# A change to a kernel

A Trainium2 kernel in raw Bass. Each change is traced through the code before it is run; then its result is given, and at the end why.

## The inputs

From the reference program:

~~~python
kernel_name = 'mk_dlrm_tower_d1_rec_r8_28bdd8'
~~~

The reference program's inputs, by name, type and shape:

~~~text
r_dense_t: float32 [512, 256]
ids: int32 [512, 26]
tbl_0: float32 [1250, 64]
tbl_1: float32 [12500, 64]
tbl_2: float32 [12500, 64]
tbl_3: float32 [1250, 64]
tbl_4: float32 [12500, 64]
tbl_5: float32 [1250, 64]
tbl_6: float32 [1250, 64]
tbl_7: float32 [1000, 64]
tbl_8: float32 [1250, 64]
tbl_9: float32 [1250, 64]
tbl_10: float32 [1000, 64]
tbl_11: float32 [1250, 64]
tbl_12: float32 [1250, 64]
tbl_13: float32 [1000, 64]
tbl_14: float32 [1000, 64]
tbl_15: float32 [125000, 64]
tbl_16: float32 [125000, 64]
tbl_17: float32 [1000, 64]
tbl_18: float32 [12500, 64]
tbl_19: float32 [1250, 64]
tbl_20: float32 [1250, 64]
tbl_21: float32 [1000, 64]
tbl_22: float32 [125000, 64]
tbl_23: float32 [12500, 64]
tbl_24: float32 [12500, 64]
tbl_25: float32 [1000, 64]
W_top1: float32 [768, 512]
b_top1: float32 [512]
W_top2: float32 [512, 256]
b_top2: float32 [256]
W_top3: float32 [256, 1]
L0_rec_Wd: float32 [128, 256]
L0_rec_gd: float32 [128]
L0_rec_bd: float32 [128]
L0_rec_Ws: float32 [128, 64]
L0_rec_gs: float32 [128]
L0_rec_bs: float32 [128]
L0_rec_Wsi: float32 [32, 26]
L0_rec_gsi: float32 [32]
L0_rec_bsi: float32 [32]
L0_rec_Wl: float32 [512, 528]
L0_rec_gl: float32 [512]
L0_rec_bl: float32 [512]
~~~

## The kernel

This version passes the check below. Parts that the changes do not touch are left out, as marked.

~~~python
from contextlib import ExitStack
import numpy as np
import concourse.bass as bass
from concourse import mybir
ALU = mybir.AluOpType
ACT = mybir.ActivationFunctionType
AX_X = mybir.AxisListType.X
F32 = mybir.dt.float32
BF16 = mybir.dt.bfloat16
I32 = mybir.dt.int32
P = 128
EPS = 1e-5
B = 512
NF = 26
D = 64
E = 128
PR = 32
DENSE = 256
OUT = 512
KEPT = 384
H1 = 512
H2 = 256
GROUP = 128
NG = B // GROUP
TILES = GROUP * NF // P
PAIRS = TILES // 2
HALF = TILES // 2
QS = 16
QUARTERS = GROUP // QS
ITEMS = PR + 2
SLOTS = QS // 2
NZ = GROUP // 2
KC = PR // 8
ROW_ONE, ROW_S, ROW_XS = 32, 64, 96
ROWS_X = ROW_XS + 1
def span(tile):
    k = tile % HALF
    return P * k // NF, (P * k + P - 1) // NF
SPANS = [span(k)[1] - span(k)[0] + 1 for k in range(HALF)]
AT = [sum(SPANS[:k]) for k in range(HALF)]
NSPAN = sum(SPANS)
# ... lines 42 to 50 left out
LAST_PAIR = [((QS * NF * (q + 1) - 1) // P) // 2 for q in range(QUARTERS)]
FIRST_TILE = [QS * NF * q // P for q in range(QUARTERS)]
STEPS = NG * PAIRS
T_AHEAD, U_AHEAD = 3, 2
NORM_LAG, GRAM_LAG, COPY_LAG = 1, 2, 3
def due(step, lag):
    g, j = divmod(step - lag, PAIRS)
    return [(g, q) for q in range(QUARTERS) if LAST_PAIR[q] == j and 0 <= g < NG]
def gram_entry(p, k):
    i, c = p % PR, 4 * k + p // PR
    return None if i == c else (i, c) if i > c else (PR - 1 - i, PR - 1 - c)
STACKING = 16 * 2 * (2 * 4 + 2)
NTU, NPY = 3, 3
def wait_if_any(eng, semaphore, value):
    if value > 0:
        eng.wait_ge(semaphore, value)
def dlrm_tower(nc, t):
    ctx = ExitStack()
    with ctx:
        def sb(name, shape, dt=F32):
            return ctx.enter_context(nc.sbuf_tensor(name, shape, dt))
        def pb(name, shape):
            return ctx.enter_context(nc.psum_tensor(name, shape, F32))
        def sem(name):
            return ctx.enter_context(nc.semaphore(name))
# ... lines 76 to 88 left out
        y_r = sb("y_r", [P, QUARTERS, QS])
        T = sb("T", [P, GROUP, ITEMS])
        gram = sb("gram", [2 * PR, 2, ITEMS, NZ])
        zn = sb("zn", [P, KC, 2, NZ])
        zr = sb("zr", [P, KC, 2, NZ])
        zx = sb("zx", [P, 2, NZ])
        f_bn = sb("f_bn", [P, 6])
        f_mv = sb("f_mv", [P, 2])
        f_sd = sb("f_sd", [P, 1])
        f_r = sb("f_r", [P, 1])
        znorm = sb("znorm", [P, KEPT])
        zT = sb("zT", [P, KEPT // P, GROUP])
        h1 = sb("h1", [P, H1 // P, GROUP])
        h2 = sb("h2", [P, H2 // P, GROUP])
        y_row = sb("y_row", [1, B])
        wbd = sb("wbd", [P, NSPAN, PR])
        proj_w = sb("proj_w", [P, P + 2 * E])
        ident = proj_w[:, 0:P]
# ... lines 107 to 124 left out
        denseT = sb("denseT", [P, DENSE // P, B])
# ... lines 126 to 131 left out
        xs = sb("xs", [P, NG, 2, NZ])
        wl = sb("wl", [P, KC, OUT])
        wlx = sb("wlx", [PR, OUT])
        wl5 = sb("wl5", [P, OUT])
# ... lines 136 to 143 left out
        glbl = sb("glbl", [P, 2, KEPT // P])
        w1 = sb("w1", [P, (KEPT + DENSE) // P, H1])
        b1 = sb("b1", [P, H1 // P])
        w2 = sb("w2", [P, H1 // P, H2])
        b2 = sb("b2", [P, H2 // P])
        w3 = sb("w3", [P, H2 // P])
        ones = sb("ones", [P, 9])
        eps = sb("eps", [P, 1])
        warm = sb("warm", [P, 1])
        TU = [pb(f"tu{i}", [P, 512]) for i in range(NTU)]
        PY = [pb(f"py{i}", [P, QS, PR]) for i in range(NPY)]
        PZ = pb("pz", [P, 512])
        PZv = PZ[:, 0:SLOTS * ITEMS].rearrange("p (b c) -> p b c", c=ITEMS)
        PF = pb("pf", [P, 512])
# ... lines 158 to 165 left out
        consts_ready = sem("consts_ready")
# ... lines 167 to 170 left out
        f_done = sem("f_done")
        tz_done = sem("tz_done")
        m1_done = sem("m1_done")
        m2_done = sem("m2_done")
        m3_done = sem("m3_done")
# ... lines 176 to 187 left out
        gram_ready = sem("gram_ready")
        f_sd_ready = sem("f_sd_ready")
        zT_ready = sem("zT_ready")
        h1_ready = sem("h1_ready")
        h2_ready = sem("h2_ready")
        y_ready = sem("y_ready")
# ... lines 194 to 197 left out
        zx_xs_ready = sem("zx_xs_ready")
# ... lines 199 to 214 left out
        f_bn_ready = sem("f_bn_ready")
        f_mv_ready = sem("f_mv_ready")
        f_r_ready = sem("f_r_ready")
        znorm_ready = sem("znorm_ready")
        stacked = sem("stacked")
        turned = sem("turned")
        merged = sem("merged")
        stored = sem("stored")
        block = ctx.enter_context(nc.Block())
        @block.sync
        def _(sp):
            sp.dma_start(index_parts[:, :], t["index_parts"]).then_inc(l_ids, 16)
            sp.dma_start(proj_w[:, :], t["proj_w"]).then_inc(l_proj, 16)
            sp.dma_start(bias9[:, 0:E], t["bs"].partition_broadcast(9)).then_inc(l_nine, 16)
            sp.dma_start(sel9[:, :, :], t["sel9"]).then_inc(l_nine, 16)
            sp.wait_ge(gathered[0], 32)
            for dst, src in ((wl, "wl"), (wlx, "wlx"), (gb, "gb"), (sel, "sel"), (gbsi, "gbsi"), (mask, "mask"),
                             (glbl, "glbl"), (w1, "w1"), (b1, "b1"), (w2, "w2"), (b2, "b2"), (w3, "w3")):
                sp.dma_start(dst[tuple(slice(None) for _ in dst.shape)], t[src]).then_inc(l_late, 16)
            def stack(g, samples):
                sp.wait_ge(gram_ready, g * QUARTERS + samples.stop // SLOTS)
                wait_if_any(sp, f_done, g)
                for h in range(2):
                    of = gram[PR * h:PR * h + PR, g % 2, :, samples]
                    for r in range(4):
                        sp.dma_start(zn[PR * r:PR * r + PR, :, h, samples], of[:, r:PR // 2:4, :]).then_inc(stacked, 16)
                        sp.dma_start(zr[PR * r:PR * r + PR, :, h, samples],
                                     of[:, PR - 1 - r:PR // 2 - 1:-4, :]).then_inc(stacked, 16)
                    sp.dma_start(zx[0:PR, h, samples], of[:, PR, :]).then_inc(stacked, 16)
                    sp.dma_start(zx[ROW_S:ROW_S + PR, h, samples], of[:, PR + 1, :]).then_inc(stacked, 16)
            sp.wait_ge(consts_ready, 7)
            for g in range(NG):
                stack(g, slice(0, NZ))
            sp.wait_ge(y_ready, NG)
            sp.dma_start(t["out"].rearrange("b one -> one b"), y_row[:, :]).then_inc(stored, 16)
            sp.wait_ge(stored, 16)
        @block.gpsimd
        def _(pool):
            pool.memset(eps[:, :], EPS).then_inc(consts_ready, 1)
            pool.memset(ones[:, :], 1.0).then_inc(consts_ready, 1)
            pool.wait_ge(l_ids, 16)
            def gather(tiles):
                for k in tiles:
                    pool.indirect_dma_start(
                        emb[:, k, :], None, t["tables"],
                        bass.IndirectOffsetOnAxis(ap=rows_at[:, k // HALF, k % HALF:k % HALF + 1], axis=0),
                    ).then_inc(gathered[k // 2], 16)
            pool.tensor_tensor(rows_at[:, :, :], ids.rearrange("p (h k) -> p h k", k=HALF),
                               bases.unsqueeze(1).to_broadcast([P, NG * TILES // HALF, HALF]),
                               ALU.add).then_inc(rows_ready, 1)
            pool.wait_ge(rows_ready, 1)
            gather(range(HALF))
            pool.memset(T[:, :, PR + 1:PR + 2], 1.0).then_inc(consts_ready, 1)
            pool.memset(fold[:, :, :], 0.0).then_inc(consts_ready, 1)
            pool.memset(foldx[:, :], 0.0).then_inc(consts_ready, 1)
            pool.memset(zx[:, :, :], 0.0).then_inc(consts_ready, 1)
            pool.wait_ge(consts_ready, 6)
            pool.memset(zx[ROW_ONE:ROW_ONE + 1, :, :], 1.0).then_inc(consts_ready, 1)
            pool.wait_ge(consts_ready, 7)
            gather(range(HALF, NG * TILES))
        @block.tensor
        def _(pe):
            def transposes(g, j):
                pe.wait_ge(gathered[g * PAIRS + j], 32)
                wait_if_any(pe, proj_ready, g * PAIRS + j + 1 - NTU)
                pe.transpose(TU[(PAIRS * g + j) % NTU][:, 0:P], emb[:, g * TILES + 2 * j:g * TILES + 2 * j + 2, :].rearrange("p t d -> p (t d)"),
                             ident).then_inc(t_done, 1)
            def project(g, j):
                pe.wait_ge(embT_ready, g * PAIRS + j + 1)
                pe.matmul(TU[(PAIRS * g + j) % NTU][:, P:P + 2 * E], embT[:, j, :], proj_w[:, P:],
                          start=True, stop=True).then_inc(u_done, 1)
            def combine(g, j):
                pe.wait_ge(proj_ready, g * PAIRS + j + 1)
                for tile in (2 * j, 2 * j + 1):
                    if g == 0 and tile < HALF:
                        pe.wait_ge(wbd_ready, tile + 1)
                    for q, col, n, at in pieces(tile):
                        if tile == FIRST_TILE[q]:
                            wait_if_any(pe, T_ready, g * QUARTERS + q + 1 - NPY)
                            pe.matmul(PY[(QUARTERS * g + q) % NPY][:, :, :].rearrange("p b c -> p (b c)"), bias_l[:, :],
                                      bias_r[:, :, :].rearrange("p b c -> p (b c)"),
                                      start=True, stop=False, skip_group_check=True)
                        mm = pe.matmul(PY[(QUARTERS * g + q) % NPY][:, :, :].rearrange("p b c -> p (b c)")[:, col:col + n],
                                       proj[:, j, tile % 2, :],
                                       wbd[:, :, :].rearrange("p b c -> p (b c)")[:, at:at + n],
                                       start=False, stop=col + n == QS * PR, skip_group_check=True)
                mm.then_inc(y_done, 1)
            def gram_products(g, q):
                pe.wait_ge(T_ready, g * QUARTERS + q + 1)
                if q == 0:
                    pe.wait_ge(xcol_ready, g + 1)
                wait_if_any(pe, gram_ready, g * QUARTERS + q)
                for s in range(QS):
                    h, b = s % 2, s // 2
                    of = T[:, QS * q + s, 0:ITEMS]
                    mm = pe.matmul(PZ[PR * h:PR * h + PR, ITEMS * b:ITEMS * (b + 1)], of[:, 0:PR], of,
                                   start=True, stop=True)
                mm.then_inc(z_done, 1)
            def flat_layer(g, chunks):
                for k in chunks:
                    if k == 0:
                        pe.wait_ge(merged, g + 1)
                        pe.wait_ge(zx_xs_ready, g + 1)
                        wait_if_any(pe, y_ready, g)
                        if g == 0:
                            pe.wait_ge(wl5_ready, 1)
                            pe.wait_ge(wl_ready, KC)
                    if k < KC:
                        mm = pe.matmul(PF[:, :], zn[:, k, :, :].rearrange("p h b -> p (h b)"), wl[:, k, :],
                                       start=(k == 0), stop=False)
                    else:
                        pe.matmul(PF[:, :], zx[0:ROWS_X, :, :].rearrange("p h b -> p (h b)"), wl5[0:ROWS_X, :],
                                  start=False, stop=True).then_inc(f_done, 1)
            def z_transposes(g):
                pe.wait_ge(znorm_ready, g + 1)
                for c in range(KEPT // P):
                    mm = pe.transpose(PF[:, P * c:P * c + P], znorm[:, P * c:P * c + P], ident)
                mm.then_inc(tz_done, 1)
            def mlp1(g, columns):
                pe.wait_ge(zT_ready, g + 1)
                for m in columns:
                    for n, c in enumerate((3, 4, 0, 1, 2)):
                        rhs = zT[:, c, :] if c < 3 else denseT[:, c - 3, bass.ds(g * GROUP, GROUP)]
                        mm = pe.matmul(PF[:, P * m:P * m + P], w1[:, c, P * m:P * m + P], rhs,
                                       start=(n == 0), stop=(n == 4))
                mm.then_inc(m1_done, 1)
            def mlp2(g):
                pe.wait_ge(h1_ready, g + 1)
                for m in range(H2 // P):
                    for c in range(H1 // P):
                        mm = pe.matmul(PF[:, P * m:P * m + P], w2[:, c, P * m:P * m + P], h1[:, c, :],
                                       start=(c == 0), stop=(c == H1 // P - 1))
                mm.then_inc(m2_done, 1)
            def mlp3(g):
                pe.wait_ge(h2_ready, g + 1)
                for c in range(H2 // P):
                    mm = pe.matmul(PF[0:1, 0:GROUP], w3[:, c:c + 1], h2[:, c, :],
                                   start=(c == 0), stop=(c == H2 // P - 1))
                mm.then_inc(m3_done, 1)
            def last_layers(g, since):
                if since == 8:
                    flat_layer(g, (0, 1))
                if since == 9:
                    flat_layer(g, (2, 3))
                if since == 10:
                    flat_layer(g, (4,))
                if since == 12:
                    z_transposes(g)
                if since == 14:
                    mlp1(g, (0, 1))
                if since == 15:
                    mlp1(g, (2, 3))
                if since == 17:
                    mlp2(g)
                if since == 19:
                    mlp3(g)
            def bias_sums():
                pe.wait_ge(wsi_ready, 1)
                pe.matmul(PZ[0:9, 0:PR], ones[0:NF, :], wsi_rows[0:NF, 0, :], start=True, stop=True).then_inc(sc_done, 1)
            def x_projected():
                pe.wait_ge(wd_ready, 1)
# ... lines 376 to 389 left out
            def folded_weights():
                pe.wait_ge(fold_ready, 1)
                pe.wait_ge(xs_ready, 1)
                for k in range(KC):
                    pe.matmul(PF[0:ROWS_X, :], fold[:, k, :], wl[:, k, :], start=(k == 0), stop=False)
                pe.matmul(PF[0:ROWS_X, :], foldx[:, :], wlx[:, :], start=False, stop=True).then_inc(w5_done, 1)
# ... lines 396 to 404 left out
            pe.wait_ge(bias_ready, 1)
            for pair in range(2, T_AHEAD):
                transposes(0, pair)
            for step in range(STEPS + 2 * PAIRS):
                g, j = divmod(step, PAIRS)
                if step < STEPS:
                    combine(g, j)
                if step + U_AHEAD < STEPS:
                    project(*divmod(step + U_AHEAD, PAIRS))
                if step + T_AHEAD < STEPS:
# ... lines 415 to 420 left out
                    folded_weights()
                for group, quarter in due(step, GRAM_LAG):
                    gram_products(group, quarter)
                for group in range(NG):
                    last_layers(group, step - PAIRS * (group + 1))
        @block.scalar
        def _(act):
            act.dma_start(comb_w[:, :], t["comb_w"]).then_inc(l_comb, 16)
            act.dma_start(wdT[:, :, :], t["wdT"]).then_inc(l_dense, 16)
            act.dma_start(denseT[:, :, :], t["denseT"]).then_inc(l_dense, 16)
            def embT_copy(g, j):
                act.wait_ge(t_done, g * PAIRS + j + 1)
                act.activation(embT[:, j, :], TU[(PAIRS * g + j) % NTU][:, 0:P], ACT.Copy).then_inc(embT_ready, 1)
            def u_spread(g, j):
                act.wait_ge(u_done, g * PAIRS + j + 1)
                for i in range(2):
                    a = act.activation(junk[:, i, :], TU[(PAIRS * g + j) % NTU][:, P + E * i:P + E * (i + 1)], ACT.Square,
                                       scale=float(E) ** -0.5, accum_out=u_ms[:, j, i:i + 1])
                a.then_inc(u_ms_ready, 1)
                act.wait_ge(u_ms_ready, g * PAIRS + j + 1)
                act.activation(u_sd[:, j, :], u_ms[:, j, :], ACT.Sqrt, bias=eps[:, :]).then_inc(u_sd_ready, 1)
            def y_square(g, q):
                act.wait_ge(y_done, g * PAIRS + LAST_PAIR[q] + 1)
                act.activation(ysq[:, q % 2, :, :], PY[(QUARTERS * g + q) % NPY][:, :, :], ACT.Square,
                               scale=float(PR) ** -0.5).then_inc(ysq_ready, 1)
            def y_spread(g, q):
                act.wait_ge(y_ms_ready, g * QUARTERS + q + 1)
                act.activation(y_sd[:, q, :], y_ms[:, q, :], ACT.Sqrt, bias=eps[:, :]).then_inc(y_sd_ready, 1)
            def gram_copy(g, q):
                act.wait_ge(z_done, g * QUARTERS + q + 1)
                wait_if_any(act, stacked, STACKING * (g - 1))
                act.activation(gram[:, g % 2, :, SLOTS * q:SLOTS * (q + 1)], PZv[0:2 * PR].rearrange("p b c -> p c b"),
                               ACT.Copy).then_inc(gram_ready, 1)
            def x_columns(g):
                wait_if_any(act, z_done, g * QUARTERS)
                act.activation(T[:, :, PR], xT[:, bass.ds(g * GROUP, GROUP)], ACT.Copy).then_inc(xcol_ready, 1)
            def last_layers(g, since):
                if since == 3:
                    wait_if_any(act, f_done, g)
                    act.activation(zx[ROW_XS:ROW_XS + 1, :, :].rearrange("p h b -> p (h b)"),
                                   xs[ROW_XS:ROW_XS + 1, g, :, :].rearrange("p h b -> p (h b)"),
                                   ACT.Copy).then_inc(zx_xs_ready, 1)
                if since == 11:
                    act.wait_ge(f_mv_ready, g + 1)
                    act.activation(f_sd[:, :], f_mv[:, 1:2], ACT.Sqrt, bias=eps[:, :]).then_inc(f_sd_ready, 1)
                if since == 12:
                    act.wait_ge(tz_done, g + 1)
                    for c in range(KEPT // P):
                        a = act.activation(zT[:, c, :].rearrange("p (b h) -> p h b", h=2),
                                           PF[:, P * c:P * c + P].rearrange("p (h b) -> p h b", h=2),
                                           ACT.Identity, scale=glbl[:, 0, c:c + 1], bias=glbl[:, 1, c:c + 1])
                    a.then_inc(zT_ready, 1)
                if since == 15:
                    act.wait_ge(m1_done, 2 * g + 2)
                    for m in range(H1 // P):
                        a = act.activation(h1[:, m, :], PF[:, P * m:P * m + P], ACT.Relu, bias=b1[:, m:m + 1])
                    a.then_inc(h1_ready, 1)
                if since == 18:
                    act.wait_ge(m2_done, g + 1)
                    for m in range(H2 // P):
                        a = act.activation(h2[:, m, :], PF[:, P * m:P * m + P], ACT.Relu, bias=b2[:, m:m + 1])
                    a.then_inc(h2_ready, 1)
                if since == 20:
                    act.wait_ge(m3_done, g + 1)
                    act.activation(y_row[0:1, bass.ds(g * GROUP, GROUP)], PF[0:1, 0:GROUP],
                                   ACT.Copy).then_inc(y_ready, 1)
            def x_spread():
                act.wait_ge(x_done, 1)
                for g in range(NG):
# ... lines 490 to 492 left out
                act.wait_ge(x_ms_ready, 1)
                act.activation(x_sd[:, :], x_ms[:, :], ACT.Sqrt, bias=eps[:, :]).then_inc(x_sd_ready, 1)
            def x_scaled():
                act.wait_ge(xt_done, 1)
                act.activation(xT[:, :], PF[:, :], ACT.Identity, scale=gdbd[:, 0:1],
                               bias=gdbd[:, 1:2]).then_inc(xT_ready, 1)
            act.wait_ge(consts_ready, 2)
            act.activation(warm[:, :], eps[:, :], ACT.Sqrt)
            act.wait_ge(l_comb, 16)
# ... lines 502 to 505 left out
            u_spread(0, 1)
            for pair in range(2, T_AHEAD):
                embT_copy(0, pair)
            for step in range(STEPS + 2 * PAIRS):
                g, j = divmod(step, PAIRS)
                if step == PAIRS:
                    act.wait_ge(l_late, 16 * 12)
                    act.wait_ge(consts_ready, 7)
                for group, quarter in due(step, COPY_LAG):
                    gram_copy(group, quarter)
                for group, quarter in due(step, 0):
# ... lines 517 to 527 left out
                if step == 4:
                    act.wait_ge(xs_done, 1)
                    act.activation(xs[ROW_XS:ROW_XS + 1, :, :, :].rearrange("p g h b -> p g b h"),
                                   PF[0:1, :].rearrange("p (g b h) -> p g b h", g=NG, h=2),
                                   ACT.Copy).then_inc(xs_ready, 1)
                if step == 10:
                    act.wait_ge(w5_done, 1)
                    act.activation(wl5[0:ROWS_X, :], PF[0:ROWS_X, :], ACT.Copy).then_inc(wl5_ready, 1)
                for group in range(NG):
                    last_layers(group, step - PAIRS * (group + 1))
        @block.vector
        def _(dve):
            steps = [0]
            def chain(ins):
                steps[0] += 1
                ins.then_inc(dve_setup, 1)
                dve.wait_ge(dve_setup, steps[0])
            def centre(w, m, n):
                chain(dve.tensor_reduce(m, w, AX_X, ALU.add))
                chain(dve.tensor_scalar(m, m, -1.0 / n, None, ALU.mult))
                bc = m.unsqueeze(2).to_broadcast([*w.shape]) if len(w.shape) == 3 else m.to_broadcast([*w.shape])
                return dve.tensor_tensor(w, w, bc, ALU.add)
# ... lines 550 to 562 left out
            def place(k):
                n = SPANS[k]
                dve.tensor_tensor(wbd[:, AT[k]:AT[k] + n, :], wsi_rows[:, k, :].unsqueeze(1).to_broadcast([P, n, PR]),
                                  in_span[:, AT[k]:AT[k] + n].unsqueeze(2).to_broadcast([P, n, PR]),
                                  ALU.mult).then_inc(wbd_ready, 1)
            def x_normalised():
                dve.wait_ge(x_sd_ready, 1)
                dve.reciprocal(x_r[:, :], x_sd[:, :]).then_inc(x_r_ready, 1)
                dve.wait_ge(x_r_ready, 1)
                dve.tensor_tensor(x_rows[:, :, :], PF[:, :].rearrange("p (g e) -> p g e", e=E),
                                  x_r[:, :].unsqueeze(2).to_broadcast([P, NG, E]), ALU.mult).then_inc(x_rows_ready, 1)
            def fold_weights():
                dve.wait_ge(l_late, 16 * 12)
                dve.wait_ge(consts_ready, 7)
                ga, gB, ba, bB = (gb[:, i, :] for i in range(4))
                chain(dve.tensor_tensor(gg[:, 0, :], ga, gB, ALU.mult))
                chain(dve.tensor_tensor(gg[:, 1, :], ga, bB, ALU.mult))
                chain(dve.tensor_tensor(gg[:, 2, :], gB, ba, ALU.mult))
                chain(dve.tensor_tensor(gg[:, 3, :], ba, bB, ALU.mult))
                chain(dve.tensor_tensor(fold_b[:, :, :], sel[:, 1, :, :],
                                        gg[:, 2, :].unsqueeze(2).to_broadcast([P, KC, PR]), ALU.mult))
                to = fold[:, :, ROW_S:ROW_S + PR]
                chain(dve.tensor_tensor(to, sel[:, 0, :, :], gg[:, 1, :].unsqueeze(2).to_broadcast([P, KC, PR]), ALU.mult))
                chain(dve.tensor_tensor(to, to, fold_b[:, :, :], ALU.add))
                chain(dve.tensor_scalar(fold[:, :, ROW_ONE:ROW_ONE + 1], gg[:, 3, :].unsqueeze(2), float(E), None,
                                        ALU.mult))
                chain(dve.tensor_scalar(foldx[:, 0:PR], ident[0:PR, 0:PR], gbsi[:, 0:1], None, ALU.mult))
                dve.tensor_copy(foldx[:, ROW_XS:ROW_XS + 1], gbsi[:, 1:2]).then_inc(fold_ready, 1)
            def scale_wl(k):
                dve.wait_ge(w5_done, 1)
                dve.tensor_scalar(wl[:, k, :], wl[:, k, :], gg[:, 0, k:k + 1], None, ALU.mult).then_inc(wl_ready, 1)
            def project(g, j):
                dve.wait_ge(u_sd_ready, g * PAIRS + j + 1)
                dve.reciprocal(u_r[:, j, :], u_sd[:, j, :]).then_inc(u_r_ready, 1)
                dve.wait_ge(u_r_ready, g * PAIRS + j + 1)
                for i in range(2):
                    a = dve.scalar_tensor_tensor(out=proj[:, j, i, :], in0=TU[(PAIRS * g + j) % NTU][:, P + E * i:P + E * (i + 1)],
                                                 scalar=u_r[:, j, i:i + 1], in1=gs_b,
                                                 op0=ALU.mult, op1=ALU.mult)
                a.then_inc(proj_ready, 1)
            def y_sums(g, q):
                dve.wait_ge(ysq_ready, g * QUARTERS + q + 1)
                dve.tensor_reduce(y_ms[:, q, :], ysq[:, q % 2, :, :], AX_X, ALU.add).then_inc(y_ms_ready, 1)
            def normalise(g, q):
                dve.wait_ge(y_sd_ready, g * QUARTERS + q + 1)
                dve.reciprocal(y_r[:, q, :], y_sd[:, q, :]).then_inc(y_r_ready, 1)
                dve.wait_ge(y_r_ready, g * QUARTERS + q + 1)
                dve.tensor_tensor(T[:, QS * q:QS * (q + 1), 0:PR], PY[(QUARTERS * g + q) % NPY][:, :, :],
                                  y_r[:, q, :].unsqueeze(2).to_broadcast([P, QS, PR]), ALU.mult).then_inc(T_ready, 1)
            def merge(g):
                dve.wait_ge(stacked, STACKING * (g + 1))
                flat = zr[:, :, :, :].rearrange("p k h b -> p (k h b)")
                dve.stream_shuffle(flat, flat, [PR - 1 - i for i in range(PR)]).then_inc(turned, 1)
                dve.wait_ge(turned, g + 1)
                dve.copy_predicated(zn[:, :, :, :].rearrange("p k h b -> p k (h b)"),
                                    mask[:, :].unsqueeze(2).to_broadcast([P, KC, GROUP]),
                                    zr[:, :, :, :].rearrange("p k h b -> p k (h b)")).then_inc(merged, 1)
            def last_layers(g, since):
                if since == 7:
                    merge(g)
                if since == 11:
                    dve.wait_ge(f_done, g + 1)
                    dve.bn_stats(f_bn[:, :], PF[:, :]).then_inc(f_bn_ready, 1)
                    dve.wait_ge(f_bn_ready, g + 1)
                    dve.bn_aggr(f_mv[:, :], f_bn[:, :]).then_inc(f_mv_ready, 1)
                if since == 12:
                    dve.wait_ge(f_sd_ready, g + 1)
                    dve.reciprocal(f_r[:, :], f_sd[:, :]).then_inc(f_r_ready, 1)
                    dve.wait_ge(f_r_ready, g + 1)
                    dve.tensor_scalar(znorm[:, :], PF[:, 0:KEPT], f_mv[:, 0:1], f_r[:, :],
                                      ALU.subtract, ALU.mult).then_inc(znorm_ready, 1)
            dve.wait_ge(l_proj, 16)
            centre(wsT, ws_m[:, :], E).then_inc(wsT_ready, 1)
            dve.wait_ge(l_comb, 16)
# ... lines 637 to 645 left out
            place(3)
            project(0, 1)
            x_normalised()
            for step in range(STEPS + 2 * PAIRS):
                g, j = divmod(step, PAIRS)
                for tile in (2 * step + 4, 2 * step + 5):
                    if tile < HALF:
                        place(tile)
                for group, quarter in due(step, NORM_LAG):
                    normalise(group, quarter)
                for group in range(NG):
                    if step - PAIRS * (group + 1) == 12:
                        last_layers(group, 12)
                for group, quarter in due(step, 0):
                    y_sums(group, quarter)
                if step + U_AHEAD < STEPS:
                    project(*divmod(step + U_AHEAD, PAIRS))
                if step == 6:
                    fold_weights()
                if 10 <= step < 10 + KC:
                    scale_wl(step - 10)
                for group in range(NG):
                    if step - PAIRS * (group + 1) != 12:
                        last_layers(group, step - PAIRS * (group + 1))
def layouts(inputs):
    f32 = np.float32
    a = {k: np.asarray(v) for k, v in inputs.items()}
# ... lines 673 to 686 left out
    out["comb_w"] = np.concatenate([wsi_rows.reshape(P, HALF * PR), in_span, np.tile(a["L0_rec_gs"], (P, 1)),
# ... lines 688 to 697 left out
    wl = np.zeros((P, KC, OUT), f32)
# ... lines 699 to 712 left out
    glbl = np.stack([a["L0_rec_gl"][:KEPT], a["L0_rec_bl"][:KEPT]])
    out["glbl"] = np.ascontiguousarray(glbl.reshape(2, KEPT // P, P).transpose(2, 0, 1))
    w1 = np.concatenate([a["W_top1"][:KEPT], a["W_top1"][OUT:]], axis=0)
# ... lines 716 to 721 left out
def kernel(**inputs):
# ... lines 723 to 726 left out
    t = {k[:-5]: nc.dram_tensor(k, v.shape, mybir.dt.from_np(v.dtype), kind="ExternalInput").ap()
         for k, v in arrays.items()}
    t["out"] = nc.dram_tensor("y_dram", (B, 1), F32, kind="ExternalOutput").ap()
# ... lines 730 to 733 left out
~~~

## The check

Each version is built for the chip and then run in the instruction-level simulator with its race detector on. The run must end, and the outputs must be finite and agree with the reference within bounds. A version can fail by a data race, a semaphore race, a deadlock, NaN or inf, wrong values, a read of memory that it has not written, or a refusal by the build. The simulator fills memory that was never written with NaN and refuses most reads of bytes that still belong to an earlier tile.

## Change 1, to the kernel above

~~~diff
--- before.py
+++ after.py
@@ -60,6 +60,9 @@
     i, c = p % PR, 4 * k + p // PR
     return None if i == c else (i, c) if i > c else (PR - 1 - i, PR - 1 - c)
 STACKING = 16 * 2 * (2 * 4 + 2)
+ACT_PARTS = [(1, 3)]
+DVE_PARTS = [(h, r) for h in range(2) for r in range(4) if (h, r) not in ACT_PARTS]
+EARLY = NZ // 2
 NTU, NPY = 3, 3
 def wait_if_any(eng, semaphore, value):
     if value > 0:
@@ -89,9 +92,9 @@
         y_r = sb("y_r", [P, QUARTERS, QS])
         T = sb("T", [P, GROUP, ITEMS])
         gram = sb("gram", [2 * PR, 2, ITEMS, NZ])
-        zn = sb("zn", [P, KC, 2, NZ])
-        zr = sb("zr", [P, KC, 2, NZ])
-        zx = sb("zx", [P, 2, NZ])
+        zn = [sb(f"zn{i}", [P, KC, 2, NZ]) for i in range(2)]
+        zr = [sb(f"zr{i}", [P, KC, 2, NZ]) for i in range(2)]
+        zx = [sb(f"zx{i}", [P, 2, NZ]) for i in range(2)]
         f_bn = sb("f_bn", [P, 6])
         f_mv = sb("f_mv", [P, 2])
         f_sd = sb("f_sd", [P, 1])
@@ -217,9 +220,18 @@
         f_r_ready = sem("f_r_ready")
         znorm_ready = sem("znorm_ready")
         stacked = sem("stacked")
+        late_stacked = sem("late_stacked")
         turned = sem("turned")
         merged = sem("merged")
         stored = sem("stored")
+        def f_bank(g):
+            return PF if g < NG - 1 else PY[0][:, :, :].rearrange("p b c -> p (b c)")
+        def layer1(g, m):
+            return PF[:, P * m:P * m + P] if g < NG - 1 else [*TU, PY[2][:, :, :].rearrange("p b c -> p (b c)")][m][:, 0:P]
+        def layer2(g, m):
+            return PF[:, P * m:P * m + P] if g < NG - 1 else [PF, PZ][m][:, 0:P]
+        def layer3(g):
+            return PF[0:1, 0:GROUP] if g < NG - 1 else TU[0][0:1, 0:GROUP]
         block = ctx.enter_context(nc.Block())
         @block.sync
         def _(sp):
@@ -233,18 +245,19 @@
                 sp.dma_start(dst[tuple(slice(None) for _ in dst.shape)], t[src]).then_inc(l_late, 16)
             def stack(g, samples):
                 sp.wait_ge(gram_ready, g * QUARTERS + samples.stop // SLOTS)
-                wait_if_any(sp, f_done, g)
+                wait_if_any(sp, f_done, g - 1)
                 for h in range(2):
                     of = gram[PR * h:PR * h + PR, g % 2, :, samples]
                     for r in range(4):
-                        sp.dma_start(zn[PR * r:PR * r + PR, :, h, samples], of[:, r:PR // 2:4, :]).then_inc(stacked, 16)
-                        sp.dma_start(zr[PR * r:PR * r + PR, :, h, samples],
+                        sp.dma_start(zn[g % 2][PR * r:PR * r + PR, :, h, samples], of[:, r:PR // 2:4, :]).then_inc(stacked, 16)
+                        sp.dma_start(zr[g % 2][PR * r:PR * r + PR, :, h, samples],
                                      of[:, PR - 1 - r:PR // 2 - 1:-4, :]).then_inc(stacked, 16)
-                    sp.dma_start(zx[0:PR, h, samples], of[:, PR, :]).then_inc(stacked, 16)
-                    sp.dma_start(zx[ROW_S:ROW_S + PR, h, samples], of[:, PR + 1, :]).then_inc(stacked, 16)
-            sp.wait_ge(consts_ready, 7)
-            for g in range(NG):
+                    sp.dma_start(zx[g % 2][0:PR, h, samples], of[:, PR, :]).then_inc(stacked, 16)
+                    sp.dma_start(zx[g % 2][ROW_S:ROW_S + PR, h, samples], of[:, PR + 1, :]).then_inc(stacked, 16)
+            sp.wait_ge(consts_ready, 9)
+            for g in range(NG - 1):
                 stack(g, slice(0, NZ))
+            stack(NG - 1, slice(0, EARLY))
             sp.wait_ge(y_ready, NG)
             sp.dma_start(t["out"].rearrange("b one -> one b"), y_row[:, :]).then_inc(stored, 16)
             sp.wait_ge(stored, 16)
@@ -267,10 +280,12 @@
             pool.memset(T[:, :, PR + 1:PR + 2], 1.0).then_inc(consts_ready, 1)
             pool.memset(fold[:, :, :], 0.0).then_inc(consts_ready, 1)
             pool.memset(foldx[:, :], 0.0).then_inc(consts_ready, 1)
-            pool.memset(zx[:, :, :], 0.0).then_inc(consts_ready, 1)
-            pool.wait_ge(consts_ready, 6)
-            pool.memset(zx[ROW_ONE:ROW_ONE + 1, :, :], 1.0).then_inc(consts_ready, 1)
+            for i in range(2):
+                pool.memset(zx[i][:, :, :], 0.0).then_inc(consts_ready, 1)
             pool.wait_ge(consts_ready, 7)
+            for i in range(2):
+                pool.memset(zx[i][ROW_ONE:ROW_ONE + 1, :, :], 1.0).then_inc(consts_ready, 1)
+            pool.wait_ge(consts_ready, 9)
             gather(range(HALF, NG * TILES))
         @block.tensor
         def _(pe):
@@ -315,58 +330,69 @@
                     if k == 0:
                         pe.wait_ge(merged, g + 1)
                         pe.wait_ge(zx_xs_ready, g + 1)
-                        wait_if_any(pe, y_ready, g)
+                        if g < NG - 1:
+                            wait_if_any(pe, y_ready, g)
                         if g == 0:
                             pe.wait_ge(wl5_ready, 1)
                             pe.wait_ge(wl_ready, KC)
                     if k < KC:
-                        mm = pe.matmul(PF[:, :], zn[:, k, :, :].rearrange("p h b -> p (h b)"), wl[:, k, :],
+                        mm = pe.matmul(f_bank(g)[:, :], zn[g % 2][:, k, :, :].rearrange("p h b -> p (h b)"), wl[:, k, :],
                                        start=(k == 0), stop=False)
                     else:
-                        pe.matmul(PF[:, :], zx[0:ROWS_X, :, :].rearrange("p h b -> p (h b)"), wl5[0:ROWS_X, :],
+                        pe.matmul(f_bank(g)[:, :], zx[g % 2][0:ROWS_X, :, :].rearrange("p h b -> p (h b)"), wl5[0:ROWS_X, :],
                                   start=False, stop=True).then_inc(f_done, 1)
             def z_transposes(g):
                 pe.wait_ge(znorm_ready, g + 1)
                 for c in range(KEPT // P):
-                    mm = pe.transpose(PF[:, P * c:P * c + P], znorm[:, P * c:P * c + P], ident)
+                    mm = pe.transpose(f_bank(g)[:, P * c:P * c + P], znorm[:, P * c:P * c + P], ident)
                 mm.then_inc(tz_done, 1)
-            def mlp1(g, columns):
-                pe.wait_ge(zT_ready, g + 1)
+            def mlp1(g, columns, chunks=(3, 4, 0, 1, 2)):
+                if 0 in chunks:
+                    pe.wait_ge(zT_ready, g + 1)
                 for m in columns:
-                    for n, c in enumerate((3, 4, 0, 1, 2)):
-                        rhs = zT[:, c, :] if c < 3 else denseT[:, c - 3, bass.ds(g * GROUP, GROUP)]
-                        mm = pe.matmul(PF[:, P * m:P * m + P], w1[:, c, P * m:P * m + P], rhs,
-                                       start=(n == 0), stop=(n == 4))
-                mm.then_inc(m1_done, 1)
+                    for c in chunks:
+                        rhs = zT[:, c, :] if c < 3 else denseT[:, c - 3, GROUP * g:GROUP * (g + 1)]
+                        mm = pe.matmul(layer1(g, m), w1[:, c, P * m:P * m + P], rhs,
+                                       start=(c == 3), stop=(c == 2))
+                    if chunks[-1] == 2:
+                        mm.then_inc(m1_done, 1)
             def mlp2(g):
-                pe.wait_ge(h1_ready, g + 1)
-                for m in range(H2 // P):
+                if g < NG - 1:
+                    pe.wait_ge(h1_ready, (g + 1) * (H1 // P))
+                    for m in range(H2 // P):
+                        for c in range(H1 // P):
+                            mm = pe.matmul(layer2(g, m), w2[:, c, P * m:P * m + P], h1[:, c, :],
+                                           start=(c == 0), stop=(c == H1 // P - 1))
+                else:
+                    pe.wait_ge(y_ready, g)
                     for c in range(H1 // P):
-                        mm = pe.matmul(PF[:, P * m:P * m + P], w2[:, c, P * m:P * m + P], h1[:, c, :],
-                                       start=(c == 0), stop=(c == H1 // P - 1))
+                        pe.wait_ge(h1_ready, g * (H1 // P) + c + 1)
+                        for m in range(H2 // P):
+                            mm = pe.matmul(layer2(g, m), w2[:, c, P * m:P * m + P], h1[:, c, :],
+                                           start=(c == 0), stop=(c == H1 // P - 1))
                 mm.then_inc(m2_done, 1)
             def mlp3(g):
                 pe.wait_ge(h2_ready, g + 1)
                 for c in range(H2 // P):
-                    mm = pe.matmul(PF[0:1, 0:GROUP], w3[:, c:c + 1], h2[:, c, :],
+                    mm = pe.matmul(layer3(g), w3[:, c:c + 1], h2[:, c, :],
                                    start=(c == 0), stop=(c == H2 // P - 1))
                 mm.then_inc(m3_done, 1)
             def last_layers(g, since):
-                if since == 8:
+                if since == 9:
                     flat_layer(g, (0, 1))
-                if since == 9:
+                if since == 10:
                     flat_layer(g, (2, 3))
-                if since == 10:
+                if since == 11:
                     flat_layer(g, (4,))
-                if since == 12:
+                if since == 14:
                     z_transposes(g)
-                if since == 14:
+                if since == 15:
                     mlp1(g, (0, 1))
-                if since == 15:
+                if since == 16:
                     mlp1(g, (2, 3))
-                if since == 17:
+                if since == 18:
                     mlp2(g)
-                if since == 19:
+                if since == 20:
                     mlp3(g)
             def bias_sums():
                 pe.wait_ge(wsi_ready, 1)
@@ -405,10 +431,9 @@
             pe.wait_ge(bias_ready, 1)
             for pair in range(2, T_AHEAD):
                 transposes(0, pair)
-            for step in range(STEPS + 2 * PAIRS):
+            for step in range(STEPS):
                 g, j = divmod(step, PAIRS)
-                if step < STEPS:
-                    combine(g, j)
+                combine(g, j)
                 if step + U_AHEAD < STEPS:
                     project(*divmod(step + U_AHEAD, PAIRS))
                 if step + T_AHEAD < STEPS:
@@ -421,8 +446,21 @@
                     folded_weights()
                 for group, quarter in due(step, GRAM_LAG):
                     gram_products(group, quarter)
-                for group in range(NG):
+                for group in range(g):
                     last_layers(group, step - PAIRS * (group + 1))
+            last = NG - 1
+            gram_products(last, QUARTERS - 2)
+            z_transposes(last - 1)
+            gram_products(last, QUARTERS - 1)
+            mlp1(last - 1, (0, 1, 2, 3))
+            flat_layer(last, (0, 1, 2, 3, 4))
+            mlp2(last - 1)
+            mlp1(last, (0, 1, 2, 3), (3, 4))
+            mlp3(last - 1)
+            z_transposes(last)
+            mlp1(last, (0, 1, 2, 3), (0, 1, 2))
+            mlp2(last)
+            mlp3(last)
         @block.scalar
         def _(act):
             act.dma_start(comb_w[:, :], t["comb_w"]).then_inc(l_comb, 16)
@@ -454,36 +492,60 @@
             def x_columns(g):
                 wait_if_any(act, z_done, g * QUARTERS)
                 act.activation(T[:, :, PR], xT[:, bass.ds(g * GROUP, GROUP)], ACT.Copy).then_inc(xcol_ready, 1)
+            def x_sums_copy(g):
+                wait_if_any(act, f_done, g - 1)
+                act.activation(zx[g % 2][ROW_XS:ROW_XS + 1, :, :].rearrange("p h b -> p (h b)"),
+                               xs[ROW_XS:ROW_XS + 1, g, :, :].rearrange("p h b -> p (h b)"),
+                               ACT.Copy).then_inc(zx_xs_ready, 1)
+            def f_spread(g):
+                act.wait_ge(f_mv_ready, g + 1)
+                act.activation(f_sd[:, :], f_mv[:, 1:2], ACT.Sqrt, bias=eps[:, :]).then_inc(f_sd_ready, 1)
+            def z_scaled(g):
+                act.wait_ge(tz_done, g + 1)
+                for c in range(KEPT // P):
+                    a = act.activation(zT[:, c, :].rearrange("p (b h) -> p h b", h=2),
+                                       f_bank(g)[:, P * c:P * c + P].rearrange("p (h b) -> p h b", h=2),
+                                       ACT.Identity, scale=glbl[:, 0, c:c + 1], bias=glbl[:, 1, c:c + 1])
+                a.then_inc(zT_ready, 1)
+            def h1_relu(g):
+                if g < NG - 1:
+                    act.wait_ge(m1_done, (g + 1) * (H1 // P))
+                for m in range(H1 // P):
+                    if g == NG - 1:
+                        act.wait_ge(m1_done, g * (H1 // P) + m + 1)
+                    act.activation(h1[:, m, :], layer1(g, m), ACT.Relu, bias=b1[:, m:m + 1]).then_inc(h1_ready, 1)
+            def h2_relu(g):
+                act.wait_ge(m2_done, g + 1)
+                for m in range(H2 // P):
+                    a = act.activation(h2[:, m, :], layer2(g, m), ACT.Relu, bias=b2[:, m:m + 1])
+                a.then_inc(h2_ready, 1)
+            def y_copy(g):
+                act.wait_ge(m3_done, g + 1)
+                act.activation(y_row[0:1, GROUP * g:GROUP * (g + 1)], layer3(g),
+                               ACT.Copy).then_inc(y_ready, 1)
             def last_layers(g, since):
                 if since == 3:
-                    wait_if_any(act, f_done, g)
-                    act.activation(zx[ROW_XS:ROW_XS + 1, :, :].rearrange("p h b -> p (h b)"),
-                                   xs[ROW_XS:ROW_XS + 1, g, :, :].rearrange("p h b -> p (h b)"),
-                                   ACT.Copy).then_inc(zx_xs_ready, 1)
-                if since == 11:
-                    act.wait_ge(f_mv_ready, g + 1)
-                    act.activation(f_sd[:, :], f_mv[:, 1:2], ACT.Sqrt, bias=eps[:, :]).then_inc(f_sd_ready, 1)
+                    x_sums_copy(g)
                 if since == 12:
-                    act.wait_ge(tz_done, g + 1)
-                    for c in range(KEPT // P):
-                        a = act.activation(zT[:, c, :].rearrange("p (b h) -> p h b", h=2),
-                                           PF[:, P * c:P * c + P].rearrange("p (h b) -> p h b", h=2),
-                                           ACT.Identity, scale=glbl[:, 0, c:c + 1], bias=glbl[:, 1, c:c + 1])
-                    a.then_inc(zT_ready, 1)
-                if since == 15:
-                    act.wait_ge(m1_done, 2 * g + 2)
-                    for m in range(H1 // P):
-                        a = act.activation(h1[:, m, :], PF[:, P * m:P * m + P], ACT.Relu, bias=b1[:, m:m + 1])
-                    a.then_inc(h1_ready, 1)
-                if since == 18:
-                    act.wait_ge(m2_done, g + 1)
-                    for m in range(H2 // P):
-                        a = act.activation(h2[:, m, :], PF[:, P * m:P * m + P], ACT.Relu, bias=b2[:, m:m + 1])
-                    a.then_inc(h2_ready, 1)
-                if since == 20:
-                    act.wait_ge(m3_done, g + 1)
-                    act.activation(y_row[0:1, bass.ds(g * GROUP, GROUP)], PF[0:1, 0:GROUP],
-                                   ACT.Copy).then_inc(y_ready, 1)
+                    f_spread(g)
+                if since == 14:
+                    z_scaled(g)
+                if since == 16:
+                    h1_relu(g)
+                if since == 19:
+                    h2_relu(g)
+                if since == 21:
+                    y_copy(g)
+            def late_stack(g, samples):
+                for h, r in ACT_PARTS:
+                    of = gram[PR * h:PR * h + PR, g % 2, :, samples]
+                    act.activation(zn[g % 2][PR * r:PR * r + PR, :, h, samples], of[:, r:PR // 2:4, :], ACT.Copy)
+                    act.activation(zr[g % 2][PR * r:PR * r + PR, :, h, samples], of[:, PR - 1 - r:PR // 2 - 1:-4, :], ACT.Copy)
+                for h in range(2):
+                    of = gram[PR * h:PR * h + PR, g % 2, :, samples]
+                    act.activation(zx[g % 2][0:PR, h, samples], of[:, PR, :], ACT.Copy)
+                    a = act.activation(zx[g % 2][ROW_S:ROW_S + PR, h, samples], of[:, PR + 1, :], ACT.Copy)
+                a.then_inc(late_stacked, 1)
             def x_spread():
                 act.wait_ge(x_done, 1)
                 for g in range(NG):
@@ -506,11 +568,11 @@
             u_spread(0, 1)
             for pair in range(2, T_AHEAD):
                 embT_copy(0, pair)
-            for step in range(STEPS + 2 * PAIRS):
+            for step in range(STEPS):
                 g, j = divmod(step, PAIRS)
-                if step == PAIRS:
+                if step == 12:
                     act.wait_ge(l_late, 16 * 12)
-                    act.wait_ge(consts_ready, 7)
+                    act.wait_ge(consts_ready, 9)
                 for group, quarter in due(step, COPY_LAG):
                     gram_copy(group, quarter)
                 for group, quarter in due(step, 0):
@@ -533,8 +595,23 @@
                 if step == 10:
                     act.wait_ge(w5_done, 1)
                     act.activation(wl5[0:ROWS_X, :], PF[0:ROWS_X, :], ACT.Copy).then_inc(wl5_ready, 1)
-                for group in range(NG):
+                for group in range(g):
                     last_layers(group, step - PAIRS * (group + 1))
+            last = NG - 1
+            gram_copy(last, QUARTERS - 2)
+            z_scaled(last - 1)
+            gram_copy(last, QUARTERS - 1)
+            act.wait_ge(gram_ready, NG * QUARTERS)
+            late_stack(last, slice(EARLY, NZ))
+            x_sums_copy(last)
+            h1_relu(last - 1)
+            f_spread(last)
+            h2_relu(last - 1)
+            z_scaled(last)
+            y_copy(last - 1)
+            h1_relu(last)
+            h2_relu(last)
+            y_copy(last)
         @block.vector
         def _(dve):
             steps = [0]
@@ -573,7 +650,7 @@
                                   x_r[:, :].unsqueeze(2).to_broadcast([P, NG, E]), ALU.mult).then_inc(x_rows_ready, 1)
             def fold_weights():
                 dve.wait_ge(l_late, 16 * 12)
-                dve.wait_ge(consts_ready, 7)
+                dve.wait_ge(consts_ready, 9)
                 ga, gB, ba, bB = (gb[:, i, :] for i in range(4))
                 chain(dve.tensor_tensor(gg[:, 0, :], ga, gB, ALU.mult))
                 chain(dve.tensor_tensor(gg[:, 1, :], ga, bB, ALU.mult))
@@ -610,27 +687,37 @@
                 dve.tensor_tensor(T[:, QS * q:QS * (q + 1), 0:PR], PY[(QUARTERS * g + q) % NPY][:, :, :],
                                   y_r[:, q, :].unsqueeze(2).to_broadcast([P, QS, PR]), ALU.mult).then_inc(T_ready, 1)
             def merge(g):
-                dve.wait_ge(stacked, STACKING * (g + 1))
-                flat = zr[:, :, :, :].rearrange("p k h b -> p (k h b)")
+                flat = zr[g % 2][:, :, :, :].rearrange("p k h b -> p (k h b)")
                 dve.stream_shuffle(flat, flat, [PR - 1 - i for i in range(PR)]).then_inc(turned, 1)
                 dve.wait_ge(turned, g + 1)
-                dve.copy_predicated(zn[:, :, :, :].rearrange("p k h b -> p k (h b)"),
+                dve.copy_predicated(zn[g % 2][:, :, :, :].rearrange("p k h b -> p k (h b)"),
                                     mask[:, :].unsqueeze(2).to_broadcast([P, KC, GROUP]),
-                                    zr[:, :, :, :].rearrange("p k h b -> p k (h b)")).then_inc(merged, 1)
+                                    zr[g % 2][:, :, :, :].rearrange("p k h b -> p k (h b)")).then_inc(merged, 1)
+            def late_stack(g, samples):
+                for h, r in DVE_PARTS:
+                    of = gram[PR * h:PR * h + PR, g % 2, :, samples]
+                    dve.tensor_copy(zn[g % 2][PR * r:PR * r + PR, :, h, samples], of[:, r:PR // 2:4, :])
+                    a = dve.tensor_copy(zr[g % 2][PR * r:PR * r + PR, :, h, samples], of[:, PR - 1 - r:PR // 2 - 1:-4, :])
+                a.then_inc(late_stacked, 1)
+            def z_stats(g):
+                dve.wait_ge(f_done, g + 1)
+                dve.bn_stats(f_bn[:, :], f_bank(g)[:, :]).then_inc(f_bn_ready, 1)
+                dve.wait_ge(f_bn_ready, g + 1)
+                dve.bn_aggr(f_mv[:, :], f_bn[:, :]).then_inc(f_mv_ready, 1)
+            def z_normalised(g):
+                dve.wait_ge(f_sd_ready, g + 1)
+                dve.reciprocal(f_r[:, :], f_sd[:, :]).then_inc(f_r_ready, 1)
+                dve.wait_ge(f_r_ready, g + 1)
+                dve.tensor_scalar(znorm[:, :], f_bank(g)[:, 0:KEPT], f_mv[:, 0:1], f_r[:, :],
+                                  ALU.subtract, ALU.mult).then_inc(znorm_ready, 1)
             def last_layers(g, since):
-                if since == 7:
+                if since == 8:
+                    dve.wait_ge(stacked, STACKING * (g + 1))
                     merge(g)
-                if since == 11:
-                    dve.wait_ge(f_done, g + 1)
-                    dve.bn_stats(f_bn[:, :], PF[:, :]).then_inc(f_bn_ready, 1)
-                    dve.wait_ge(f_bn_ready, g + 1)
-                    dve.bn_aggr(f_mv[:, :], f_bn[:, :]).then_inc(f_mv_ready, 1)
                 if since == 12:
-                    dve.wait_ge(f_sd_ready, g + 1)
-                    dve.reciprocal(f_r[:, :], f_sd[:, :]).then_inc(f_r_ready, 1)
-                    dve.wait_ge(f_r_ready, g + 1)
-                    dve.tensor_scalar(znorm[:, :], PF[:, 0:KEPT], f_mv[:, 0:1], f_r[:, :],
-                                      ALU.subtract, ALU.mult).then_inc(znorm_ready, 1)
+                    z_stats(g)
+                if since == 13:
+                    z_normalised(g)
             dve.wait_ge(l_proj, 16)
             centre(wsT, ws_m[:, :], E).then_inc(wsT_ready, 1)
             dve.wait_ge(l_comb, 16)
@@ -646,16 +733,13 @@
             place(3)
             project(0, 1)
             x_normalised()
-            for step in range(STEPS + 2 * PAIRS):
+            for step in range(STEPS):
                 g, j = divmod(step, PAIRS)
                 for tile in (2 * step + 4, 2 * step + 5):
                     if tile < HALF:
                         place(tile)
                 for group, quarter in due(step, NORM_LAG):
                     normalise(group, quarter)
-                for group in range(NG):
-                    if step - PAIRS * (group + 1) == 12:
-                        last_layers(group, 12)
                 for group, quarter in due(step, 0):
                     y_sums(group, quarter)
                 if step + U_AHEAD < STEPS:
@@ -664,9 +748,18 @@
                     fold_weights()
                 if 10 <= step < 10 + KC:
                     scale_wl(step - 10)
-                for group in range(NG):
-                    if step - PAIRS * (group + 1) != 12:
-                        last_layers(group, step - PAIRS * (group + 1))
+                for group in range(g):
+                    last_layers(group, step - PAIRS * (group + 1))
+            last = NG - 1
+            z_normalised(last - 1)
+            normalise(last, QUARTERS - 1)
+            dve.wait_ge(stacked, STACKING * NG)
+            dve.wait_ge(gram_ready, NG * QUARTERS)
+            late_stack(last, slice(EARLY, NZ))
+            dve.wait_ge(late_stacked, 2)
+            merge(last)
+            z_stats(last)
+            z_normalised(last)
 def layouts(inputs):
     f32 = np.float32
     a = {k: np.asarray(v) for k, v in inputs.items()}
~~~

### Trace

1. Hunks in order.
   - New `ACT_PARTS`, `DVE_PARTS` and `EARLY` = 32.
   - `zn`, `zr`, `zx` become pairs indexed by `g % 2`.
   - New semaphore `late_stacked`; `f_bank`, `layer1`, `layer2`, `layer3` move the last group's outputs to PY[0], TU[0..2]/PY[2], PF/PZ and TU[0].
   - SP `stack` waits `f_done` >= g-1 (was g); the last group stacks only samples 0:32.
   - Pool memsets two `zx`; `consts_ready` reaches 9.
   - PE: per-column `m1_done`, per-chunk `h1_ready`, shifted `since`, loop cut to 52 steps with a written tail.
   - ACT and DVE: the same split, `late_stack`, and tails.

2. Constants: PAIRS = 13, STEPS = 52, LAST_PAIR = 1,3,4,6,8,9,11,12. `consts_ready`: eps, ones, T, fold, foldx give 5, two zx give 7, two rows give 9. Pool waits 7 before writing ROW_ONE, and the users wait 9. ACT's first zx write is at step 16, after its wait at step 12. The counts agree.

3. Is any loop work lost by stopping at step 51? For group 3, gram products q6 and q7 fall at steps 52 and 53, copies at 53 and 54, and normalise q7 at 52; each is in a tail. Copy q5 is at 39+9+3 = 51, inside the loop. For group 2, flat is at since 9 to 11 (steps 48 to 50), `z_stats` and `f_spread` at 51, and the rest is in the tails. Nothing is missing or doubled.

4. Do the tails wait in a circle? PE: gram 6, z_transposes(2), gram 7, mlp1(2), flat(3), mlp2(2), mlp1(3) over chunks 3 and 4, mlp3(2), z_transposes(3), and so on. ACT supplies gram 6, zT(2), gram 7, late stack, zx row, h1(2), then `f_spread(3)`. DVE supplies znorm(2), T q7, merge(3), stats. flat(3) needs merged 4, whose inputs come before anything waiting on flat(3). mlp3(2) needs `h2_relu(2)`, which follows `f_spread(3)`, itself fed by flat(3) already issued. `mlp2(3)` needs `y_ready` 3 from `y_copy(2)`, after mlp3(2). No cycle.

5. Are the borrowed banks free? Quarter (24+q)%3 puts q6 in PY[0], q7 in PY[1], q5 in PY[2]. PE waits `T_ready` 31 and 32 before flat(3) writes PY[0] and mlp1(3) writes PY[2]. The TU banks are covered by `proj_ready` 52 in combine(3,12). PZ's last reader is the gram copy behind `gram_ready` 32, which DVE awaits before merged 4, which PE awaits. PF in mlp2(3) is behind `y_ready` 3. The Trainium skill's PSUM page says a first matmul clears the bits of its whole bank in the written quadrants; the four open layer-1 groups sit in four banks, and the two layer-2 groups in two. These accesses close.

6. Counts: `m1_done` rises 4 per group; groups 0 to 2 wait 4, 8, 12, and the last waits 13 to 16. `h1_ready` likewise: 4, 8, 12, then 13 to 16. h1 overwritten while mlp2(2) reads it? ACT has awaited `m2_done` 3 in `h2_relu(2)`. zT is behind `m1_done` 12, h2 behind `m3_done` 3, and znorm behind the chain tz_done 3, `f_sd_ready` 4. All ordered.

7. Late stack: does each half of the last group have a writer? Samples 0:32 come from 20 DMAs, 32:64 from engines. ACT takes (1,3) plus all zx rows; DVE takes the other seven parts. Each engine increments once and DVE waits 2, so both are needed. Both read gram after `gram_ready` 32. Operands are SBUF blocks of 32 partitions starting at multiples of 32, legal for both engines. The early DMA reads gram samples 0:32, while later copies write 32:64. Nothing overlaps.

8. Buffer reuse: stack(2) rewrites zn[0], zr[0], zx[0] after `f_done` 1, which is flat(0). stack(3) follows `f_done` 2, which is flat(1). The data ordering of the slots is right if `stacked` is trusted.

9. Can `stacked` be trusted? One semaphore counts every stack DMA. STACKING = 16·2·10 = 320, and `merge(g)` follows `dve.wait_ge(stacked, STACKING * (g + 1))`. Formerly `wait_if_any(sp, f_done, g)` held stack(g) until flat(g-1), hence after merge(g-1). Now it is `f_done` >= g-1, so does something else keep stack(g+1) behind the wait for stack(g)?
   - g+1 = 1: the gate is `gram_ready` 16, from copy (1,7) at step 28. ACT passed `f_spread(0)` at step 25, which implies flat(0), merged 1 and stacked 320. Ordered.
   - g+1 = 2: the gate is `gram_ready` 24, at step 41; `f_spread(1)` was at step 38. Ordered.
   - g+1 = 3: the stop is 32, so the gate is 24 + 32//8 = 28, from copy (3,3) at step 39+6+3 = 48. `f_spread(2)` is only at step 51.

10. Is there another route for the third case? Copy (3,3) needs `z_done` 28 from PE step 47, which needs `T_ready` 28 from DVE step 46. `merge(2)` and its wait for 960 stand at the end of DVE step 47. Copy (3,3) also waits stacked 640, which covers only stack(1). SP's other wait, `f_done` 2, covers only group 1. PE first meets merged 3 at step 48, after the products at step 47. Of ACT's step-47 work, `y_sums` on DVE precedes the merge in its step, and transposes of pair 50 need `proj_ready` 48, produced at DVE step 45. The left-out ACT loop lines hold calls that the diff does not touch. No printed route puts stack(3) behind stack(2)'s completion or DVE's wait for 960.

11. Consequence: with stack(2) unfinished, increments from stack(3) can carry `stacked` to 960 and release merge(2). The Trainium skill's DMA page says two DMAs in flight sharing one semaphore make such a wait pass early, and that completion is not FIFO per issuing engine. In simulated time stack(2) starts about step 41 and stack(3) about step 48, so values would probably be right; a check on ordering would still object. The other DMA semaphores are either fully awaited or per pair, as with `gathered[k // 2]`.

12. Weighing: banks, tails, counts and the late stack close. The SBUF growth is 4.5 KiB and the total cannot be formed. The surviving fault is the wait for 960 on `stacked`, which increments of two unordered DMA batches can meet. It is a fault of order rather than of likely values, so the forecast is a semaphore race, with some chance that the detector judges only the actual timing.

Verdict before the run: it fails with a semaphore race (chance of passing: 27 in 100).

### Result

The version failed with a semaphore race.

~~~text
SemaphoreRace: SP (I-136) increments semaphore 212:stacked from 960 to 976 and is not ordered after DVE (I-3011)'s wait for it >= 960, which can be met by SP (I-114) (incremented it to 656), SP (I-115) (incremented it to 672), SP (I-116) (incremented it to 688), SP (I-117) (incremented it to 704), SP (I-118) (incremented it to 720), SP (I-119) (incremented it to 736), SP (I-120) (incremented it to 752), SP (I-121) (incremented it to 768), SP (I-122) (incremented it to 784), SP (I-123) (incremented it to 800), SP (I-124) (incremented it to 816), SP (I-125) (incremented it to 832), SP (I-126) (incremented it to 848), SP (I-127) (incremented it to 864), SP (I-128) (incremented it to 880), SP (I-129) (incremented it to 896), SP (I-130) (incremented it to 912), SP (I-131) (incremented it to 928), SP (I-132) (incremented it to 944), SP (I-133) (incremented it to 960) and also by SP (I-115) (in
~~~

## Trying a fix

Steps 9 to 11 found this. I-136 takes `stacked` from 960 to 976, so it opens `stack(3)`, and I-3011 is DVE's wait before `merge(2)`; the message is cut at its end. SP must wait for the preceding stacks' full count before adding to the shared semaphore.

~~~diff
--- before.py
+++ after.py
@@ -247,4 +247,5 @@
                 sp.wait_ge(gram_ready, g * QUARTERS + samples.stop // SLOTS)
                 wait_if_any(sp, f_done, g - 1)
+                wait_if_any(sp, stacked, STACKING * g)
                 for h in range(2):
                     of = gram[PR * h:PR * h + PR, g % 2, :, samples]
~~~

Before `stack(3)` SP awaits 960, so each of its increments follows every increment that DVE's wait counts; the waits for 320 and 640 gain the same order. The new wait rests only on DMAs SP has already issued, so it adds no circle. The paired buffers and the gate `f_done` >= g-1 stay. All 20 DMAs remain in the last stack, so 1280 is still reached. The remaining risk is a fault in the tails or the late stack that this race hid. Chance of passing: 88 in 100.

The patched version passed the check.

The run confirms that ordering `stack(3)` after the 960 counted increments cures the race and that the rest passes in the simulator; the patched version was not run on a chip. Correction: the waits for 320 and 640 do not "gain the same order"; the gates `gram_ready` 16 and 24 already gave it. Given up: `stack(3)`'s DMAs can no longer overlap unfinished ones of `stack(2)`, though these write other buffers.

## Why change 1 failed

Of the DMA increments on one semaphore, one that a `>=` wait did not count must be ordered after that wait or after the increments it counted. Before the change, `wait_if_any(sp, f_done, g)` put `stack(3)` behind flat layer 2, hence behind `merged` 3 and DVE's wait. By the Trainium skill's DMA page a chip could pass the wait early and merge stale `zn` or `zr`; the two stacks would have to overlap, which was not run.

The trace in hindsight. The forecast was right. Steps 9 and 10 decided it, and both hold: the gate of 28 opens at step 48, `f_spread(2)` comes only at step 51, and no printed route leads from the wait for 960 to `stack(3)`. The race report bears out step 11's order of events.

Step 10 rested partly on left-out ACT lines, and step 11's "values would probably be right" was a guess about timing that the result does not test. The open doubt in step 12, whether the detector judges only actual timing, is settled: it objects to missing order. The bank, tail and late-stack steps are supported by the patched version passing in the simulator with those lines unchanged.

To carry over. When double buffering loosens the wait before a batch of DMAs, check that the next batch's first increment on a shared cumulative semaphore is still ordered after the consumer's wait for the previous batch, or after the increments that wait counts, especially where the last batch starts on a smaller count.
